# A change to a kernel

A Trainium2 kernel in raw Bass. Each change is traced through the code before it is run; then its result is given, and at the end why.

## The inputs

The reference program's inputs, by name, type and shape:

~~~text
L0_attn_a_hidden_states: float32 [2, 512, 512]
L0_attn_a_q_codes: int32 [512, 4096]
L0_attn_a_q_scales: float32 [4, 4096]
L0_attn_a_k_codes: int32 [512, 1024]
L0_attn_a_k_scales: float32 [4, 1024]
L0_attn_a_v_codes: int32 [512, 1024]
L0_attn_a_v_scales: float32 [4, 1024]
L0_attn_a_o_codes: int32 [4096, 512]
L0_attn_a_o_scales: float32 [32, 512]
L0_attn_b_Wq: float32 [512, 512]
L0_attn_b_Wk: float32 [512, 128]
L0_attn_b_Wv: float32 [512, 128]
L0_attn_b_Wo: float32 [512, 512]
L0_ffn_gate_w: float32 [8, 512]
L0_ffn_lora_A: float32 [8, 64, 512]
L0_ffn_lora_B: float32 [8, 512, 64]
~~~

## The kernel

This version passes the check below. Parts that the changes do not touch are left out, as marked.

~~~python
from contextlib import ExitStack
import numpy as np
import concourse.bass as bass
from concourse import mybir
F32 = mybir.dt.float32
F16 = mybir.dt.float16
BF16 = mybir.dt.bfloat16
I32 = mybir.dt.int32
U32 = mybir.dt.uint32
ALU = mybir.AluOpType
ACT = mybir.ActivationFunctionType
AX = mybir.AxisListType.X
P = 128
B, S, D = 2, 512, 512
TOK = B * S
NT = TOK // P
ST = S // P
KT = D // P
EPS = 1e-5
A_HEADS, KV_HEADS, A_HD = 32, 8, 128
GROUP = A_HEADS // KV_HEADS
B_HEADS, B_HD = 32, 16
B_ST = 4 * B_HD
# ... lines 24 to 26 left out
PROJ_DN = 2.0 ** -18
PROJ_DN_B = 2.0 ** -15
P_UP = 2.0 ** 15
MASKED = -1e30
S_OFF = [0, P, 3 * P, 6 * P]
TRI = 10 * P
S_BANK = [(0, 0), (1, 0), (0, P), (2, 0)]
S_ORDER = (0, 2, 1, 3)
S_PLACE = {0: 0, 2: 1, 1: 2, 3: 3}
PT_BANK = [3, 4, 7]
O_BANK = [6, 6, 6, 0, 1, 2, 6, 0]
PROJ = [("k", 0), ("q", 0), ("q", 1), ("v", 0), ("q", 2), ("q", 3), ("k", 1), ("q", 4), ("v", 1), ("q", 5), ("q", 6),
        ("q", 7)]
PROJ_BANK = [3, 4, 6, 7, 6, 6, 6, 6, 6, 6, 6, 6]
# ... lines 41 to 47 left out
T_OFF = {0: 0, 1: S, 3: S + 3 * P, 2: 2 * S}
WEIGHTS = ("lora_a", "lora_b", "b_q", "b_kv", "b_o", "gate")
W_COLS = {"lora_a": KT * EXPERTS * RANK, "lora_b": KT * D, "b_q": KT * D, "b_kv": KT * 2 * KV_HEADS * B_HD,
# ... lines 51 to 56 stand in the diff
        def sb(name, shape, dt):
            return ctx.enter_context(nc.sbuf_tensor(name, shape, dt))
        def sem(name):
            return ctx.enter_context(nc.semaphore(name))
        bank = [ctx.enter_context(nc.psum_tensor(f"bank{i}", [P, 512], F32)) for i in range(8)]
        x = sb("x", [P, NT, D], F32)
        xt_hi = sb("xt_hi", [P, KT, TOK], F16)
        xt_lo = sb("xt_lo", [P, KT, TOK], F16)
        xn = sb("xn", [P, 2, D], F32)
        ident = sb("ident", [P, P], F32)
        ident_h = sb("ident_h", [P, P], F16)
        ident_b = sb("ident_b", [P, P], BF16)
# ... lines 69 to 75 stand in the diff
        mv = sb("mv", [P, NT, 2], F32)
        rstd = sb("rstd", [P, NT], F32)
        w_hi = {n: sb(f"{n}_hi", [P, W_COLS[n]], F16) for n in WEIGHTS}
        w_lo = {n: sb(f"{n}_lo", [P, W_COLS[n]], F16) for n in WEIGHTS}
# ... lines 80 to 87 left out
        c_score_b = sb("c_score_b", [P, 2], F32)
        c_out_b = sb("c_out_b", [P, 1], F32)
        c_ffn = sb("c_ffn", [P, 1], F32)
        c_gate = sb("c_gate", [P, 1], F32)
        smax = sb("smax", [P, 2, ST], F32)
        shift = sb("shift", [P, 2, ST], F32)
# ... lines 94 to 104 stand in the diff
        qcode = sa("qcode", [P, KT, 512], I32)
        qcode_f = qcode[:].bitcast(F32)
        qscale = sa("qscale", [P, KT, 512], F32)
        kvcode = sa("kvcode", [P, 2, KT, P], I32)
        kvcode_f = kvcode[:].bitcast(F32)
        kvscale = sa("kvscale", [P, 2, KT, P], F32)
        ocode = sa("ocode", [P, GROUP, D], I32)
# ... lines 112 to 125 left out
        ctx_lo = arena[:, 6144:8192].bitcast(F16).rearrange("p (s n) -> p s n", s=8)
        k_hi = arena[:, 8192:8704].bitcast(F16).rearrange("p (s n) -> p s n", s=B)
        k_lo = arena[:, 8704:9216].bitcast(F16).rearrange("p (s n) -> p s n", s=B)
        v_hi = arena[:, 9216:9728].bitcast(F16).rearrange("p (s n) -> p s n", s=B)
        v_lo = arena[:, 9728:10240].bitcast(F16).rearrange("p (s n) -> p s n", s=B)
        raw, at = {}, 0
        for n in WEIGHTS:
            raw[n] = arena[:, at:at + W_COLS[n]]
# ... lines 134 to 147 stand in the diff
        mt_lo = sb("mt_lo", [P, 2, D], F16)
        lg = sb("lg", [P, 2, 8], F32)
        top = sb("top", [P, 2, 8], F32)
# ... lines 151 to 154 left out
        exs = sb("exs", [P, 2, 1], F32)
        exr = sb("exr", [P, 2, 1], F32)
        wgt = sb("wgt", [P, 2, 2], F32)
# ... lines 158 to 163 stand in the diff
        consts, chain, amaxq_done, amaxw_done, redq, redw, invq_done, invw_done, scn_done, whi_done, wlo_done = (
            sem(n) for n in ("consts", "chain", "amaxq_done", "amaxw_done", "redq", "redw", "invq_done",
                             "invw_done", "scn_done", "whi_done", "wlo_done"))
        ln_stat, ln_rstd, xn_ready, xt_ps, xthi_done, xt_done = (sem(n) for n in (
            "ln_stat", "ln_rstd", "xn_ready", "xt_ps", "xthi_done", "xt_done"))
        d_q, d_kv, d_o = sem("d_q"), sem("d_kv"), sem("d_o")
        wfull_done = sem("wfull_done")
        whi, w32_done, q_code, kv_code, o_code = (sem(n) for n in ("whi", "w32_done", "q_code", "kv_code", "o_code"))
        q_w, kv_w, o_w = sem("q_w"), sem("kv_w"), sem("o_w")
        proj_ps, proj_read, rot_ready, rothi_done, rot_done, vhi_done = (sem(n) for n in (
            "proj_ps", "proj_read", "rot_ready", "rothi_done", "rot_done", "vhi_done"))
        s_ps, smax_done, shift_done, exp_done, rden_done, prob_done = (sem(n) for n in (
            "s_ps", "smax_done", "shift_done", "exp_done", "rden_done", "prob_done"))
        pt_ps, pthi_done, pt_done, ctx_ps, ctxhi_done, ctx_done, o_ps, o_added = (sem(n) for n in (
            "pt_ps", "pthi_done", "pt_done", "ctx_ps", "ctxhi_done", "ctx_done", "o_ps", "o_added"))
# ... lines 179 to 189 stand in the diff
        def _(sp):
            x_in = t_in["x"].rearrange("b s d -> (b s) d").rearrange("(t p) d -> p t d", p=P)
            sp.dma_start(x[:, 0:ST, :], x_in[:, 0:ST, :]).then_inc(d_x, 16)
# ... lines 193 to 198 left out
            sp.dma_start(x[:, ST:NT, :], x_in[:, ST:NT, :]).then_inc(d_x, 16)
            for dst, src in ((ident, "ident"), (mask_f, "mask"), (cos_a, "cos_a"), (sin_a, "sin_a"),
                             (cos_b, "cos_b"), (sin_b, "sin_b")):
                sp.dma_start(dst[:], t_in[src]).then_inc(d_const, 16)
            def load_q(j):
                sp.dma_start(qcode[:], t_in["q_codes"][bass.ds(j, 1)].rearrange("o p g n -> (o p) g n")
                             ).then_inc(d_q, 16)
                sp.dma_start(qscale[:].rearrange("p g n -> p (g n)"),
                             scr["q"][bass.ds(j * 2048, 2048)].partition_broadcast(P)).then_inc(d_q, 16)
            def load_kv(j):
                for i, n in enumerate("kv"):
                    sp.dma_start(kvcode[:, i], t_in[f"{n}_codes"][bass.ds(j, 1)].rearrange("o p g n -> (o p) g n")
                                 ).then_inc(d_kv, 16)
                    sp.dma_start(kvscale[:, i].rearrange("p g n -> p (g n)"),
                                 scr[n][bass.ds(j * 512, 512)].partition_broadcast(P)).then_inc(d_kv, 16)
# ... lines 214 to 243 left out
        def _(pool):
# ... lines 245 to 248 left out
            def ln_rsqrt(c, t):
                pool.wait_ge(ln_stat, 3 * (NT * c + t) + 3)
                pool.tensor_tensor(rstd[:, t:t + 1], mv[:, t, 1:2], minus_half[:], ALU.pow).then_inc(ln_rstd, 1)
# ... lines 252 to 274 left out
            def rope_lo(j, u, dst, src):
                pool.wait_ge(rothi_done, 10 * j + u + 1)
                pool.tensor_tensor(dst, rt1[:, u % 2], src, ALU.subtract).then_inc(rot_done, 1)
# ... lines 278 to 301 left out
            pool.partition_all_reduce(pow_w[:, 0:len(WEIGHTS)], amax_w[:, 0:len(WEIGHTS)], P,
                                      bass.bass_isa.ReduceOp.max).then_inc(redw, 1)
# ... lines 304 to 312 stand in the diff
                act.wait_ge(xt_ps, NT * c + t + 1)
                act.activation(xt_hi[:, :, t * P:(t + 1) * P], bank[3 + t % 2][:].rearrange("p (k n) -> p k n", k=KT),
                               ACT.Copy, scale=X_UP).then_inc(xthi_done, 1)
            def codes(j, code, code_f, loaded, count, done):
                act.wait_ge(loaded, count)
                act.activation(code_f[:].rearrange("p a b -> p (a b)") if len(code_f.shape) == 3 else
                               code_f[:].rearrange("p i a b -> p (i a b)"),
                               code[:].rearrange("p a b -> p (a b)") if len(code.shape) == 3 else
                               code[:].rearrange("p i a b -> p (i a b)"), ACT.Copy, bias=-8.0).then_inc(done, 1)
# ... lines 322 to 327 left out
            for i, n in enumerate(WEIGHTS):
                act.activation(w_hi[n][:], raw[n], ACT.Copy, scale=inv_w[:, i:i + 1]).then_inc(whi_done, 1)
            rot_hi = [k_hi[:, i] if n == "k" else q_hi[:, i] for n, i in PROJ if n != "v"]
            def rope_hi(j, u):
                act.wait_ge(rot_ready, 10 * j + u + 1)
                act.activation(rot_hi[u], rt1[:, u % 2], ACT.Copy).then_inc(rothi_done, 1)
            def v_high(j, b):
                act.wait_ge(proj_ps, 12 * j + V_AT[b] + 1)
                act.activation(v_hi[:, b], bank[PROJ_BANK[V_AT[b]]][:], ACT.Copy, scale=PROJ_DN).then_inc(vhi_done, 1)
            def exps(n, i2, score, ready, done):
                for i in S_ORDER:
                    bk, o = S_BANK[i]
                    w = (i + 1) * P
                    c = S_PLACE[i]
                    if i != 2:
                        act.wait_ge(ready, 3 * n + bk + 1)
# ... lines 344 to 353 stand in the diff
                act.activation(ctx_hi[:, s], bank[5][:], ACT.Copy, scale=1.0 / P_UP).then_inc(ctxhi_done, 1)
            def evict(j, idx):
# ... lines 356 to 359 left out
            def group(j, last):
# ... lines 361 to 363 left out
                for s in range(8):
                    if s - 1 in LATE and PROJ[LATE[s - 1]][0] == "v":
# ... lines 366 to 372 stand in the diff
                        evict(j, LATE[s - 1])
                    exps(8 * j + s, s % 2, c_score, shift_done, exp_done)
                    if s:
                        ctx_high(j, s - 1)
                    if s == 3 and not last:
                        codes(j, kvcode, kvcode_f, d_kv, 64 * (j + 1) + 64, kv_code)
# ... lines 379 to 385 stand in the diff
                group(j, False)
            group(KV_HEADS - 1, True)
            def m_high(m, src_scale):
                act.wait_ge(mt_ps, m + 1)
                act.activation(mt_hi[:, m % 2], bank[2][:], ACT.Copy, scale=src_scale).then_inc(mthi_done, 1)
            def experts(ph):
                c = 1 + 2 * ph
                m0 = ph * 2 * NT
                for t in range(NT):
# ... lines 395 to 397 left out
                    act.activation(ex[:, t % 2], dif[:, t % 2], ACT.Exp, accum_out=exs[:, t % 2]).then_inc(ex_done, 1)
                    if t:
# ... lines 400 to 430 stand in the diff
        @block.tensor
        def _(pe):
            def three(out_ap, a_hi, a_lo, b_hi, b_lo, k, n, stop=True):
                pe.matmul(out_ap, a_hi, b_hi, start=(k == 0), stop=False)
                pe.matmul(out_ap, a_hi, b_lo, start=False, stop=False)
                return pe.matmul(out_ap, a_lo, b_hi, start=False, stop=(stop and k == n - 1))
            def ln_t(c, t):
# ... lines 438 to 441 left out
                for k in range(KT):
                    mm = pe.transpose(bank[3 + t % 2][:, k * P:(k + 1) * P], xn[:, t % 2, k * P:(k + 1) * P], ident[:])
                mm.then_inc(xt_ps, 1)
# ... lines 445 to 449 left out
            def project(j, idx):
                kind, s = PROJ[idx]
                o_ap = bank[PROJ_BANK[idx]]
# ... lines 453 to 463 left out
                if kind == "v":
                    for t in range(ST):
                        c0 = (b * ST + t) * P
                        for g in range(KT):
                            mm = three(o_ap[:, t * P:(t + 1) * P], xt_hi[:, g, c0:c0 + P], xt_lo[:, g, c0:c0 + P],
                                       wkv_hi[:, 1, g], wkv_lo[:, 1, g], g, KT)
                else:
                    for g in range(KT):
# ... lines 472 to 474 left out
                        mm = three(o_ap[:], a_hi, a_lo, xt_hi[:, g, cols], xt_lo[:, g, cols], g, KT)
                mm.then_inc(proj_ps, 1)
            def scores(j, s):
                b = s // GROUP
                pe.wait_ge(rot_done, 10 * j + ROT_AT.index(PROJ.index(("q", s))) + 1)
                for i in S_ORDER:
                    bk, o = S_BANK[i]
# ... lines 482 to 484 left out
                    o_ap = bank[bk][:, o:o + w]
                    qs = slice(i * P, (i + 1) * P)
# ... lines 487 to 489 left out
                    mm = pe.matmul(bank[bk][:, o + w - P:o + w], ident_b[:], mask_b[:], start=False, stop=True)
                    if i != 0:
                        mm.then_inc(s_ps, 1)
            def transposes(n, piece, ready, need, ps, bk, i2):
                if piece == 0:
                    pe.wait_ge(ready, need)
                for k, tiles in enumerate([(0,), (1, 3), (2,)][piece]):
                    for i in range(tiles, ST):
                        o = T_OFF[tiles] - piece * S + (i - tiles) * P
                        mm = pe.transpose(bank[bk][:, o:o + P],
                                          prob[:, i2, S_OFF[i] + tiles * P:S_OFF[i] + (tiles + 1) * P], ident[:])
                mm.then_inc(ps, 1)
# ... lines 502 to 508 left out
            def a_pv(j, s):
# ... lines 510 to 514 left out
                for kt in (0, 1, 3, 2):
                    piece = {0: 0, 1: 1, 3: 1, 2: 2}[kt]
                    pe.wait_ge(pt_done, 24 * j + 3 * s + piece + 1)
                    w = S - kt * P
                    o_ap = bank[5][:, kt * P:S]
# ... lines 520 to 523 left out
                    mm = pe.matmul(o_ap, v_lo[:, b, vs], pt_hi[:, tc], start=False, stop=(kt == 2))
                mm.then_inc(ctx_ps, 1)
            def a_out(j, t):
# ... lines 527 to 536 left out
                ts = slice((t % ST) * P, (t % ST + 1) * P)
                for hh in range(GROUP):
                    if t == ST and hh == GROUP - 1:
                        pe.wait_ge(ctx_done, 8 * j + 8)
                    mm = three(bank[O_BANK[t]][:], ctx_hi[:, b * GROUP + hh, ts], ctx_lo[:, b * GROUP + hh, ts],
# ... lines 542 to 565 left out
            def back(m, src, name):
                if m >= 1:
                    pe.wait_ge(mt_done, m)
                for k in range(KT):
                    mm = pe.transpose(bank[2][:, k * P:(k + 1) * P], src[:, k * P:(k + 1) * P], ident[:])
# ... lines 571 to 576 left out
                for k in range(KT):
                    ks = slice(k * P, (k + 1) * P)
                    mm = three(bank[6 + m % 2][:], mt_hi[:, m % 2, ks], mt_lo[:, m % 2, ks], wh[:, k], wl[:, k], k, KT)
                mm.then_inc(y_ps, 1)
            def wide(out_ap, t, name, n):
                wh = w_hi[name][:].rearrange("p (k n) -> p k n", k=KT)
                wl = w_lo[name][:].rearrange("p (k n) -> p k n", k=KT)
                ts = slice(t * P, (t + 1) * P)
                for k in range(KT):
                    mm = three(out_ap, xt_hi[:, k, ts], xt_lo[:, k, ts], wh[:, k], wl[:, k], k, KT)
                return mm
            def experts(ph):
                c = 1 + 2 * ph
                m0 = ph * 2 * NT
                for t in range(NT):
# ... lines 592 to 599 left out
                    wide(bank[t % 2][:], t, "lora_a", D).then_inc(h_ps, 1)
                    if t:
                        pe.wait_ge(hs_done, f)
                        back(m0 + t - 1, hs[:, (t - 1) % 2], "lora_b")
# ... lines 604 to 668 stand in the diff
            experts(1)
        @block.vector
        def _(dve):
# ... lines 672 to 678 left out
            def power_of_two(value, inv, n, red, done):
# ... lines 680 to 685 left out
                dve.reciprocal(inv[:, 0:n], value[:, 0:n]).then_inc(red, 1)
                dve.wait_ge(red, 4)
                dve.tensor_scalar(inv[:, 0:n], inv[:, 0:n], W_UP, None, ALU.mult).then_inc(done, 1)
                dve.wait_ge(done, 1)
            def ln_stats(c, t):
# ... lines 691 to 695 left out
                dve.tensor_scalar(mv[:, t, 1:2], mv[:, t, 1:2], EPS, None, ALU.add).then_inc(ln_stat, 1)
# ... lines 697 to 754 left out
            dve.tensor_scalar(c_score_b[:, 1:2], c_score_b[:, 0:1], -k_b, None, ALU.mult).then_inc(chain, 1)
            dve.wait_ge(chain, 15)
            dve.tensor_scalar(c_score_b[:, 0:1], c_score_b[:, 0:1], k_b, None, ALU.mult).then_inc(chain, 1)
            dve.wait_ge(chain, 16)
            def rope(j, u, idx):
# ... lines 760 to 763 left out
                ps = bank[PROJ_BANK[idx]]
                dve.tensor_tensor(rt2[0:h, u % 2], ps[h:P], sin_a[h:P], ALU.mult)
                dve.tensor_tensor(rt2[h:P, u % 2], ps[0:h], sin_a[0:h], ALU.mult)
                dve.tensor_tensor(rt1[:, u % 2], ps[:], cos_a[:], ALU.mult).then_inc(proj_read, 1)
            def v_low(j, b):
                dve.wait_ge(vhi_done, 2 * j + b + 1)
                dve.scalar_tensor_tensor(out=v_lo[:, b], in0=bank[PROJ_BANK[V_AT[b]]][:], scalar=PROJ_DN,
                                         in1=v_hi[:, b], op0=ALU.mult, op1=ALU.subtract).then_inc(proj_read, 1)
            def row_max(n, i2, ps, own, done, score):
                for bk, places in enumerate(((0, 1), (2,), (3,))):
                    dve.wait_ge(ps, 3 * n + bk + 1)
                    for c in places:
                        i = S_ORDER[c]
                        o = S_BANK[i][1]
                        dve.tensor_reduce(smax[:, i2, c:c + 1], bank[bk][:, o:o + (i + 1) * P], AX,
                                          ALU.max).then_inc(own, 1)
                    c0, c1 = places[0], places[-1] + 1
# ... lines 781 to 792 stand in the diff
                dve.reciprocal(rden[:, s % 2], rsum[:, s % 2]).then_inc(rden_done, 1)
                dve.wait_ge(rden_done, n + 1)
                for i in range(ST):
# ... lines 796 to 798 left out
                    dve.tensor_scalar(pr, pr, rden[:, s % 2, c:c + 1], P_UP, ALU.mult, ALU.mult).then_inc(prob_done, 1)
            def ctx_low(j, s):
                dve.wait_ge(ctxhi_done, 8 * j + s + 1)
                dve.scalar_tensor_tensor(out=ctx_lo[:, s], in0=bank[5][:], scalar=1.0 / P_UP, in1=ctx_hi[:, s],
                                         op0=ALU.mult, op1=ALU.subtract).then_inc(ctx_done, 1)
            def o_add(j, t):
                dve.wait_ge(o_ps, NT * j + t + 1)
                dve.scalar_tensor_tensor(out=x[:, t], in0=bank[O_BANK[t]][:], scalar=c_out[:, 0:1], in1=x[:, t],
                                         op0=ALU.mult, op1=ALU.add).then_inc(o_added, 1)
# ... lines 808 to 812 left out
            with dve.Fori(0, KV_HEADS) as j:
                for idx in range(HEAD):
                    read(j, idx)
                for s in range(8):
# ... lines 817 to 823 stand in the diff
                        o_add(j, O_MID[s])
                    normalise(j, s)
                    if s:
                        ctx_low(j, s - 1)
                    if s in LATE:
                        read(j, LATE[s])
# ... lines 830 to 836 stand in the diff
                    o_add(j, t)
            def gate(ph, t):
                f = NT * ph + t
                i2 = t % 2
                g0 = 7 * f
                dve.wait_ge(g_ps, f + 1)
                dve.tensor_copy(lg[:, i2], bank[5][:, 0:EXPERTS]).then_inc(lg_done, 1)
                dve.wait_ge(lg_done, f + 1)
                dve.max(top[:, i2], lg[:, i2]).then_inc(gch, 1)
# ... lines 846 to 848 left out
                dve.max_index(topi[:, i2], top[:, i2], lg[:, i2]).then_inc(gch, 1)
                dve.wait_ge(gch, g0 + 2)
                dve.tensor_copy(topf[:, i2], topi[:, i2]).then_inc(gch, 1)
                dve.wait_ge(ex_done, f + 1)
                dve.reciprocal(exr[:, i2], exs[:, i2]).then_inc(gch, 1)
                dve.wait_ge(gch, g0 + 4)
                dve.tensor_scalar(wgt[:, i2], ex[:, i2], exr[:, i2], None, ALU.mult).then_inc(gch, 1)
# ... lines 856 to 861 left out
                dve.tensor_tensor(wfull[:, i2], oh0[:, i2], oh1[:, i2], ALU.add).then_inc(wfull_done, 1)
# ... lines 863 to 867 left out
            def m_low(m, scale):
                dve.wait_ge(mthi_done, m + 1)
                dve.scalar_tensor_tensor(out=mt_lo[:, m % 2], in0=bank[2][:], scalar=scale, in1=mt_hi[:, m % 2],
                                         op0=ALU.mult, op1=ALU.subtract).then_inc(mt_done, 1)
            def y_add(m, t, factor):
                dve.wait_ge(y_ps, m + 1)
                dve.scalar_tensor_tensor(out=x[:, t], in0=bank[6 + m % 2][:], scalar=factor[:, 0:1], in1=x[:, t],
                                         op0=ALU.mult, op1=ALU.add).then_inc(y_added, 1)
                dve.wait_ge(y_added, m + 1)
            def experts(ph, after):
# ... lines 878 to 890 left out
                m_low(m0 + NT - 1, PROJ_DN_B)
# ... lines 892 to 894 left out
            dve.wait_ge(o_added, NT * KV_HEADS)
            for t in range(NT):
# ... lines 897 to 973 stand in the diff
                ln_stats(3, t)
            experts(1, None)
def constants():
    pos = np.arange(S, dtype=np.float32)
    inv = (np.float32(1.0) / np.float32(10000.0) ** (np.arange(0, A_HD, 2, dtype=np.float32) / np.float32(A_HD)))
    f = pos[:, None] * inv.astype(np.float32)[None, :]
    cos, sin = np.cos(f).T.astype(np.float32), np.sin(f).T.astype(np.float32)
    cos_a = np.concatenate([cos, cos]) * np.float32(PROJ_DN)
    sin_a = np.concatenate([sin, -sin]) * np.float32(PROJ_DN)
    theta, factor, hi, lo, ctx_len = 500000.0, 32.0, 4.0, 1.0, 1024
    idx = np.arange(0, B_HD, 2, dtype=np.float32) / np.float32(B_HD)
    freq = np.float32(1.0 / (2.0 * np.pi)) * (np.float32(theta) ** (-idx)).astype(np.float32)
    scaled = np.where(freq < lo / ctx_len, freq / np.float32(factor), freq)
    smooth = np.clip((ctx_len * freq - np.float32(lo)) / np.float32(hi - lo), 0.0, 1.0).astype(np.float32)
    mid = (1 - smooth) * (freq / np.float32(factor)) + smooth * freq
# ... lines 989 to 999 stand in the diff
    a = {n: np.asarray(v) for n, v in inputs.items()}
    pre = "L0_attn_a_"
    tiles = lambda w: w.reshape(KT, P, -1).transpose(1, 0, 2).reshape(P, -1)
    def even_odd(w, heads):
        return w.reshape(-1, heads, A_HD // 2, 2).swapaxes(2, 3).reshape(w.shape)
    def by_group(w):
        return w.reshape(KT, P, KV_HEADS, -1).transpose(2, 1, 0, 3)
# ... lines 1007 to 1009 left out
    qs, ks = even_odd(a[pre + "q_scales"], A_HEADS), even_odd(a[pre + "k_scales"], KV_HEADS)
# ... lines 1011 to 1032 left out
~~~

## The check

Each version is built for the chip and then run in the instruction-level simulator with its race detector on. The run must end, and the outputs must be finite and agree with the reference within bounds. A version can fail by a data race, a semaphore race, a deadlock, NaN or inf, wrong values, a read of memory that it has not written, or a refusal by the build. The simulator fills memory that was never written with NaN and refuses most reads of bytes that still belong to an earlier tile.

## Change 1, to the kernel above

~~~diff
--- before.py
+++ after.py
@@ -51,6 +51,8 @@
           "b_o": KT * D, "gate": KT * EXPERTS}
 QUANT = ("q", "k", "v", "o")
 QUANT_COLS = {"q": P, "k": P // 4, "v": P // 4, "o": P}
+def T_BANK(unit):
+    return (2, 7)[unit % 2]
 def build(nc, t_in, out):
     ctx = ExitStack()
     with ctx:
@@ -69,7 +71,7 @@
         mask_f = sb("mask_f", [P, P], F32)
         mask_b = sb("mask_b", [P, P], BF16)
         cos_b = sb("cos_b", [P, ST, B_HD // 2], F32)
-        sin_b = sb("sin_b", [P, ST, B_HD // 2], F32)
+        sin_b = sb("sin_b", [P, ST, 2, B_HD // 2], F32)
         iota_e = sb("iota_e", [P, EXPERTS], F32)
         minus_half = sb("minus_half", [P, 1], F32)
         bn = sb("bn", [P, NT, 6], F32)
@@ -94,11 +96,11 @@
         rsum = sb("rsum", [P, 2, ST], F32)
         rden = sb("rden", [P, 2, ST], F32)
         prob = sb("prob", [P, 2, TRI], F32)
-        pt_hi = sb("pt_hi", [P, TRI], F16)
-        pt_lo = sb("pt_lo", [P, TRI], F16)
         a_ctx = ExitStack()
         def sa(name, shape, dt):
             return a_ctx.enter_context(nc.sbuf_tensor(name, shape, dt))
+        pt_hi = sa("pt_hi", [P, TRI], F16)
+        pt_lo = sa("pt_lo", [P, TRI], F16)
         cos_a = sa("cos_a", [P, S], F32)
         sin_a = sa("sin_a", [P, S], F32)
         scn = sa("scn", [P, sum(QUANT_COLS.values())], F32)
@@ -134,14 +136,10 @@
             at += W_COLS[n]
         assert at <= 10 * 1024
         a_ctx.close()
-        r1 = sb("r1", [P, D], F32)
-        r2 = sb("r2", [P, D], F32)
-        rot = sb("rot", [P, D], F32)
-        q_stack = sb("q_stack", [P, NT, B_HEADS * B_ST], F16)
-        k_stack = sb("k_stack", [P, NT, KV_HEADS * 2 * B_ST], F16)
+        qt_b = sb("qt_b", [P, B_HEADS // 2, TOK], F16)
+        kt_b = sb("kt_b", [P, KV_HEADS, 2, TOK], F16)
         bv_hi = sb("bv_hi", [P, NT, KV_HEADS * B_HD], F16)
         bv_lo = sb("bv_lo", [P, NT, KV_HEADS * B_HD], F16)
-        qkt = sb("qkt", [P, 6, S], F16)
         ctx_b = sb("ctx_b", [P, NT, D], F32)
         hs = sb("hs", [P, 2, D], F32)
         mt_hi = sb("mt_hi", [P, 2, D], F16)
@@ -158,6 +156,18 @@
         oh0 = sb("oh0", [P, 2, 8], F32)
         oh1 = sb("oh1", [P, 2, 8], F32)
         wfull = sb("wfull", [P, 2, 8], F32)
+        stage = ExitStack()
+        def staged(name, shape, dt):
+            return stage.enter_context(nc.sbuf_tensor(name, shape, dt))
+        rq1 = staged("rq1", [P, 2, D], F32)
+        rq2 = staged("rq2", [P, 2, D], F32)
+        rk1 = staged("rk1", [P, 2, P], F32)
+        rk2 = staged("rk2", [P, 2, P], F32)
+        q_stack = staged("q_stack", [P, 2, B_HEADS * B_ST], F16)
+        k_stack = staged("k_stack", [P, 2, KV_HEADS * B_ST], F16)
+        stage.close()
+        ptb_hi = sb("ptb_hi", [P, 2, TRI], F16)
+        ptb_lo = sb("ptb_lo", [P, 2, TRI], F16)
         scr = {n: nc.dram_tensor(f"scales_{n}", (P * QUANT_COLS[n],), F32).ap() for n in QUANT}
         d_const, d_x, d_scale, d_raw, d_scr, d_out = (sem(n) for n in (
             "d_const", "d_x", "d_scale", "d_raw", "d_scr", "d_out"))
@@ -179,11 +189,12 @@
         g_ps, lg_done, dif_done, ex_done, gch, h_ps, hs_done, mt_ps, mthi_done, mt_done, y_ps, y_added = (
             sem(n) for n in ("g_ps", "lg_done", "dif_done", "ex_done", "gch", "h_ps", "hs_done", "mt_ps",
                              "mthi_done", "mt_done", "y_ps", "y_added"))
-        bq_ps, bkv_ps, bch, bq_rot, bk_rot, bqhi, bkhi, bvhi, bqlo, bkvlo = (sem(n) for n in (
-            "bq_ps", "bkv_ps", "bch", "bq_rot", "bk_rot", "bqhi", "bkhi", "bvhi", "bqlo", "bkvlo"))
-        bt_ps, bt_done, bs_ps, bsmax, bshift, bexp, brden, bpt_ps, bpthi, bpt, bctx_ps, bctx = (sem(n) for n in (
-            "bt_ps", "bt_done", "bs_ps", "bsmax", "bshift", "bexp", "brden", "bpt_ps", "bpthi", "bpt",
-            "bctx_ps", "bctx"))
+        bq_ps, bkv_ps, bq_mul, bk_mul, bq_rot, bk_rot, bq_hi, bk_hi, bv_hi_done, bq_lo, bk_lo, bv_lo_done = (
+            sem(n) for n in ("bq_ps", "bkv_ps", "bq_mul", "bk_mul", "bq_rot", "bk_rot", "bq_hi", "bk_hi",
+                             "bv_hi_done", "bq_lo", "bk_lo", "bv_lo_done"))
+        zeros_done, bt_ps, bt_act, bt_dve = (sem(n) for n in ("zeros_done", "bt_ps", "bt_act", "bt_dve"))
+        bs_ps, bsmax, bshift, bexp, brden, bpt_ps, bpthi, bpt, bctx_ps, bctx = (sem(n) for n in (
+            "bs_ps", "bsmax", "bshift", "bexp", "brden", "bpt_ps", "bpthi", "bpt", "bctx_ps", "bctx"))
         block = ctx.enter_context(nc.Block())
         N_CONST = 6
         @block.sync
@@ -304,9 +315,24 @@
             with pool.Fori(0, KV_HEADS - 1) as j:
                 group(j, False)
             group(KV_HEADS - 1, True)
-            for c in range(1, 4):
-                for t in range(NT):
-                    ln_rsqrt(c, t)
+            for t in range(NT):
+                ln_rsqrt(1, t)
+            pool.memset(kt_b[:], 0.0).then_inc(zeros_done, 1)
+            for t in range(NT):
+                ln_rsqrt(2, t)
+            for t in range(NT):
+                i2 = t % 2
+                pool.wait_ge(bq_mul, t + 1)
+                pool.tensor_tensor(rq1[:, i2], rq1[:, i2], rq2[:, i2], ALU.add).then_inc(bq_rot, 1)
+                pool.wait_ge(bk_mul, t + 1)
+                pool.tensor_tensor(rk1[:, i2], rk1[:, i2], rk2[:, i2], ALU.add).then_inc(bk_rot, 1)
+                pool.wait_ge(bq_hi, t + 1)
+                st = q_stack[:, i2].rearrange("p (h e a d) -> p h e a d", h=B_HEADS, e=2, a=2)
+                rq = rq1[:, i2].rearrange("p (h d) -> p h d", d=B_HD).unsqueeze(2)
+                pool.tensor_tensor(st[:, :, :, 1], rq.broadcast_to([P, B_HEADS, 2, B_HD]), st[:, :, :, 0],
+                                   ALU.subtract).then_inc(bq_lo, 1)
+            for t in range(NT):
+                ln_rsqrt(3, t)
         @block.scalar
         def _(act):
             def ln_hi(c, t):
@@ -344,10 +370,10 @@
                     act.activation(prob[:, i2, S_OFF[i]:S_OFF[i] + w], bank[bk][:, o:o + w], ACT.Exp,
                                    bias=shift[:, i2, c:c + 1], scale=score[:, 0:1],
                                    accum_out=rsum[:, i2, c:c + 1]).then_inc(done, 1)
-            def pt_high(base, piece, ps, done, scale):
+            def pt_high(base, piece, ps, done, scale, pt):
                 w = S if piece < 2 else 2 * P
                 act.wait_ge(ps, base + piece + 1)
-                act.activation(pt_hi[:, piece * S:piece * S + w], bank[PT_BANK[piece]][:, 0:w], ACT.Copy,
+                act.activation(pt[:, piece * S:piece * S + w], bank[PT_BANK[piece]][:, 0:w], ACT.Copy,
                                scale=scale).then_inc(done, 1)
             def ctx_high(j, s):
                 act.wait_ge(ctx_ps, 8 * j + s + 1)
@@ -366,7 +392,7 @@
                         evict(j, LATE[s - 1])
                     if s:
                         for piece in range(3):
-                            pt_high(24 * j + 3 * (s - 1), piece, pt_ps, pthi_done, 1.0)
+                            pt_high(24 * j + 3 * (s - 1), piece, pt_ps, pthi_done, 1.0, pt_hi)
                     if s - 1 in MID:
                         evict(j, MID[s - 1])
                     if s - 1 in LATE and PROJ[LATE[s - 1]][0] != "v":
@@ -379,7 +405,7 @@
                     if s == 4 and not last:
                         codes(j, qcode, qcode_f, d_q, 32 * (j + 1) + 32, q_code)
                 for piece in range(3):
-                    pt_high(24 * j + 21, piece, pt_ps, pthi_done, 1.0)
+                    pt_high(24 * j + 21, piece, pt_ps, pthi_done, 1.0, pt_hi)
                 ctx_high(j, 7)
             act.wait_ge(wlo_done, len(WEIGHTS))
             with act.Fori(0, KV_HEADS - 1) as j:
@@ -400,31 +426,54 @@
                         m_high(m0 + t - 1, PROJ_DN_B)
                 m_high(m0 + NT - 1, PROJ_DN_B)
             experts(0)
+            def stack_high(t):
+                i2 = t % 2
+                act.wait_ge(bq_rot, t + 1)
+                st = q_stack[:, i2].rearrange("p (h e a d) -> p h e a d", h=B_HEADS, e=2, a=2)
+                rq = rq1[:, i2].rearrange("p (h d) -> p h d", d=B_HD).unsqueeze(2)
+                act.activation(st[:, :, :, 0], rq.broadcast_to([P, B_HEADS, 2, B_HD]), ACT.Copy).then_inc(bq_hi, 1)
+                act.wait_ge(bk_rot, t + 1)
+                st = k_stack[:, i2].rearrange("p (h e a d) -> p h e a d", h=KV_HEADS, e=2, a=2)
+                rk = rk1[:, i2].rearrange("p (h d) -> p h d", d=B_HD).unsqueeze(2)
+                act.activation(st[:, :, 0], rk.broadcast_to([P, KV_HEADS, 2, B_HD]), ACT.Copy).then_inc(bk_hi, 1)
+                act.wait_ge(bkv_ps, t + 1)
+                act.activation(bv_hi[:, t], bank[5 + t % 2][:, P:2 * P], ACT.Copy, scale=PROJ_DN_B).then_inc(bv_hi_done, 1)
+            def stack_out(t):
+                ts = slice(t * P, (t + 1) * P)
+                for w in range(2):
+                    act.wait_ge(bt_ps, 5 * t + w + 1)
+                    act.activation(qt_b[:, 4 * w:4 * w + 4, ts],
+                                   bank[T_BANK(5 * t + w)][:].rearrange("p (c n) -> p c n", c=4),
+                                   ACT.Copy).then_inc(bt_act, 1)
+                act.wait_ge(bt_ps, 5 * t + 5)
+                if t == 0:
+                    act.wait_ge(zeros_done, 1)
+                h = P // 2
+                kt = kt_b[:].rearrange("p (c e) f n -> p c e f n", e=2)
+                for e in range(2):
+                    for f in range(2):
+                        last = act.activation(
+                            kt[f * h:(f + 1) * h, :, e, f, ts],
+                            bank[T_BANK(5 * t + 4)][e * h:(e + 1) * h].rearrange("p (c n) -> p c n", c=4), ACT.Copy)
+                last.then_inc(bt_act, 1)
             for t in range(NT):
                 ln_hi(2, t)
-                qs = q_stack[:, t].rearrange("p (h a d) -> p h a d", h=B_HEADS, a=4)
-                ks = k_stack[:, t].rearrange("p (h u a d) -> p h u a d", h=KV_HEADS, u=2, a=4)
-                act.wait_ge(bq_rot, t + 1)
-                src = rot[:].rearrange("p (h d) -> p h d", d=B_HD)
-                for a in (0, 2):
-                    act.activation(qs[:, :, a], src, ACT.Copy).then_inc(bqhi, 1)
-                act.wait_ge(bk_rot, t + 1)
-                src = rot[:, 0:P].rearrange("p (h d) -> p h d", d=B_HD)
-                for u in range(2):
-                    for a in (0, 1):
-                        act.activation(ks[:, :, u, a], src, ACT.Copy).then_inc(bkhi, 1)
-                act.wait_ge(bkv_ps, t + 1)
-                act.activation(bv_hi[:, t], bank[5 + t % 2][:, P:2 * P], ACT.Copy, scale=PROJ_DN_B).then_inc(bvhi, 1)
-            with act.Fori(0, KV_HEADS) as j:
-                for u in range(6):
-                    act.wait_ge(bt_ps, 6 * j + u + 1)
-                    act.activation(qkt[:, u], bank[3 + u % 2][:], ACT.Copy).then_inc(bt_done, 1)
-                for s in range(9):
-                    if s:
+                if t:
+                    stack_out(t - 1)
+                stack_high(t)
+            stack_out(NT - 1)
+            def b_group(j, first):
+                for s in range(8):
+                    n = 8 * j + s
+                    if not (first and s == 0):
                         for piece in range(3):
-                            pt_high(24 * j + 3 * (s - 1), piece, bpt_ps, bpthi, P_UP)
-                    if s < 8:
-                        exps(8 * j + s, s % 2, c_score_b, bshift, bexp)
+                            pt_high(3 * n - 3, piece, bpt_ps, bpthi, P_UP, ptb_hi[:, (s - 1) % 2])
+                    exps(n, s % 2, c_score_b, bshift, bexp)
+            b_group(0, True)
+            with act.Fori(1, KV_HEADS) as j:
+                b_group(j, False)
+            for piece in range(3):
+                pt_high(3 * (8 * KV_HEADS - 1), piece, bpt_ps, bpthi, P_UP, ptb_hi[:, 1])
             for t in range(NT):
                 m_high(NT + t, 1.0 / P_UP)
             experts(1)
@@ -604,65 +653,92 @@
                 pe.wait_ge(hs_done, NT * ph + NT)
                 back(m0 + NT - 1, hs[:, (NT - 1) % 2], "lora_b")
             experts(0)
+            def stack_t(t):
+                for w in range(5):
+                    bk = bank[T_BANK(5 * t + w)]
+                    if w == 0:
+                        pe.wait_ge(bq_lo, t + 1)
+                    if w == 4:
+                        pe.wait_ge(bk_lo, t + 1)
+                    if w == 0 and t:
+                        pe.wait_ge(bt_dve, 2 * t)
+                    if w == 1 and t:
+                        pe.wait_ge(bt_act, 3 * t)
+                    if w == 2 or w == 3:
+                        pe.wait_ge(bt_act, 3 * t + w - 1)
+                    if w == 4:
+                        pe.wait_ge(bt_dve, 2 * t + 1)
+                    for c in range(4):
+                        src = (q_stack[:, t % 2, (4 * w + c) * P:(4 * w + c + 1) * P] if w < 4 else
+                               k_stack[:, t % 2, c * P:(c + 1) * P])
+                        mm = pe.matmul(bk[:, c * P:(c + 1) * P], src, ident_h[:], start=True, stop=True)
+                    mm.then_inc(bt_ps, 1)
             for t in range(NT):
                 ln_t(2, t)
                 pe.wait_ge(xt_done, NT * 2 + t + 1)
                 if t >= 2:
-                    pe.wait_ge(bq_rot, t - 1)
+                    pe.wait_ge(bq_mul, t - 1)
                 wide(bank[t % 2][:], t, "b_q", D).then_inc(bq_ps, 1)
                 if t >= 2:
-                    pe.wait_ge(bkvlo, 5 * (t - 1))
+                    pe.wait_ge(bv_lo_done, t - 1)
                 wide(bank[5 + t % 2][:, 0:2 * P], t, "b_kv", 2 * P).then_inc(bkv_ps, 1)
-            pe.wait_ge(bqlo, 2 * NT)
-            pe.wait_ge(bkvlo, 5 * NT)
-            def b_scores(j, s):
+                if t:
+                    stack_t(t - 1)
+            stack_t(NT - 1)
+            pe.wait_ge(bt_act, 3 * NT)
+            pe.wait_ge(bt_dve, 2 * NT)
+            pe.wait_ge(bv_lo_done, NT)
+            def b_scores(j, s, first):
                 hh, b = s // B, s % B
-                rows = slice((hh % 2) * B_ST, (hh % 2 + 1) * B_ST)
-                qt = qkt[rows, hh // 2 * B + b]
-                kk = qkt[rows, 4 + b]
+                n = 8 * j + s
                 for i in S_ORDER:
                     bk, o = S_BANK[i]
                     w = (i + 1) * P
-                    if i != 2 and s:
-                        pe.wait_ge(bexp, 4 * (8 * j + s - 1) + bk + 2)
-                    pe.matmul(bank[bk][:, o:o + w], qt[:, i * P:(i + 1) * P], kk[:, 0:w], start=True, stop=False)
+                    if i != 2 and not (first and s == 0):
+                        pe.wait_ge(bexp, 4 * n - 4 + bk + 2)
+                    pe.matmul(bank[bk][:, o:o + w],
+                              qt_b[:, bass.ds(2 * j + hh // 2, 1), b * S + i * P:b * S + (i + 1) * P].rearrange(
+                                  "p o n -> p (o n)"),
+                              kt_b[:, bass.ds(j, 1), hh % 2, b * S:b * S + w].rearrange("p o n -> p (o n)"),
+                              start=True, stop=False)
                     mm = pe.matmul(bank[bk][:, o + w - P:o + w], ident_b[:], mask_b[:], start=False, stop=True)
                     if i != 0:
                         mm.then_inc(bs_ps, 1)
-            def b_pv(j, s):
-                hh, b = s // B, s % B
-                if s:
-                    pe.wait_ge(bctx, 8 * j + s)
-                pe.wait_ge(bpt, 24 * j + 3 * s + 3)
+            def b_transposes(n, i2, first):
+                for piece in range(3):
+                    if not first:
+                        pe.wait_ge(bpt, 3 * n - 3 + piece + 1)
+                    transposes(n, piece, bexp, 4 * n + 4, bpt_ps, PT_BANK[piece], i2)
+            def b_pv(j, s, first):
+                b = s % B
+                n = 8 * j + s
+                if not first:
+                    pe.wait_ge(bctx, n)
+                pe.wait_ge(bpt, 3 * n + 3)
                 vc = bass.ds(j * B_HD, B_HD)
+                hi, lo = ptb_hi[:, s % 2], ptb_lo[:, s % 2]
                 for i in range(ST):
                     o_ap = bank[5][:, i * B_HD:(i + 1) * B_HD]
                     for kt in range(i + 1):
                         tc = slice(T_OFF[kt] + (i - kt) * P, T_OFF[kt] + (i - kt + 1) * P)
                         vh, vl = bv_hi[:, b * ST + kt, vc], bv_lo[:, b * ST + kt, vc]
-                        mm = three(o_ap, pt_hi[:, tc], pt_lo[:, tc], vh, vl, kt, i + 1)
+                        mm = three(o_ap, hi[:, tc], lo[:, tc], vh, vl, kt, i + 1)
                 mm.then_inc(bctx_ps, 1)
-            with pe.Fori(0, KV_HEADS) as j:
-                for u in range(6):
-                    if u >= 2:
-                        pe.wait_ge(bt_done, 6 * j + u - 1)
-                    for t in range(ST):
-                        if u < 4:
-                            src = q_stack[:, (u % 2) * ST + t, bass.ds(j * (GROUP * B_ST) + (u // 2) * P, P)]
-                        else:
-                            src = k_stack[:, (u % 2) * ST + t, bass.ds(j * P, P)]
-                        mm = pe.matmul(bank[3 + u % 2][:, t * P:(t + 1) * P], src, ident_h[:], start=True, stop=True)
-                    mm.then_inc(bt_ps, 1)
-                pe.wait_ge(bt_done, 6 * j + 6)
-                for s in range(9):
-                    if s < 8:
-                        b_scores(j, s)
-                    if s:
-                        for piece in range(3):
-                            if s > 1:
-                                pe.wait_ge(bpt, 24 * j + 3 * (s - 2) + piece + 1)
-                            transposes(s - 1, piece, bexp, 4 * (8 * j + s - 1) + 4, bpt_ps, PT_BANK[piece], (s - 1) % 2)
-                        b_pv(j, s - 1)
+            def b_group(j, first):
+                for s in range(8):
+                    b_scores(j, s, first)
+                    if not (first and s == 0):
+                        b_transposes(8 * j + s - 1, (s - 1) % 2, first and s == 1)
+                    if s >= 2:
+                        b_pv(j, s - 2, first and s == 2)
+                    elif not first:
+                        b_pv(j - 1, s + 6, False)
+            b_group(0, True)
+            with pe.Fori(1, KV_HEADS) as j:
+                b_group(j, False)
+            b_transposes(8 * KV_HEADS - 1, 1, False)
+            b_pv(KV_HEADS - 1, 6, False)
+            b_pv(KV_HEADS - 1, 7, False)
             pe.wait_ge(bctx, 8 * KV_HEADS)
             for t in range(NT):
                 back(NT + t, ctx_b[:, t], "b_o")
@@ -781,12 +857,12 @@
                     dve.wait_ge(own, 4 * n + c1)
                     dve.tensor_scalar(shift[:, i2, c0:c1], smax[:, i2, c0:c1], score[:, 1:2], None,
                                       ALU.mult).then_inc(done, 1)
-            def pt_low(base, piece, hi_done, done, scale):
+            def pt_low(base, piece, hi_done, done, scale, hi, lo):
                 w = S if piece < 2 else 2 * P
                 c = slice(piece * S, piece * S + w)
                 dve.wait_ge(hi_done, base + piece + 1)
-                dve.scalar_tensor_tensor(out=pt_lo[:, c], in0=bank[PT_BANK[piece]][:, 0:w], scalar=scale,
-                                         in1=pt_hi[:, c], op0=ALU.mult, op1=ALU.subtract).then_inc(done, 1)
+                dve.scalar_tensor_tensor(out=lo[:, c], in0=bank[PT_BANK[piece]][:, 0:w], scalar=scale, in1=hi[:, c],
+                                         op0=ALU.mult, op1=ALU.subtract).then_inc(done, 1)
             def normalise(j, s):
                 n = 8 * j + s
                 dve.wait_ge(exp_done, 4 * n + 4)
@@ -817,7 +893,7 @@
                     row_max(8 * j + s, s % 2, s_ps, smax_done, shift_done, c_score)
                     if s:
                         for piece in range(3):
-                            pt_low(24 * j + 3 * (s - 1), piece, pthi_done, pt_done, 1.0)
+                            pt_low(24 * j + 3 * (s - 1), piece, pthi_done, pt_done, 1.0, pt_hi, pt_lo)
                     if s in MID:
                         read(j, MID[s])
                     if s in O_MID:
@@ -830,7 +906,7 @@
                     if s in O_LATE:
                         o_add(j, O_LATE[s])
                 for piece in range(3):
-                    pt_low(24 * j + 21, piece, pthi_done, pt_done, 1.0)
+                    pt_low(24 * j + 21, piece, pthi_done, pt_done, 1.0, pt_hi, pt_lo)
                 o_add(j, 3)
                 ctx_low(j, 7)
                 for t in range(ST, NT):
@@ -897,77 +973,80 @@
                 ln_stats(1, t)
             experts(0, 2)
             H2 = B_HD // 2
-            ch = [0]
-            def b_rope(src, n, t):
-                heads = n // B_HD
+            def rope_products(src, o1, o2, t):
+                heads = src.shape[1] // B_HD
                 cs = cos_b[:, t % ST].unsqueeze(1)
-                sn = sin_b[:, t % ST].unsqueeze(1)
                 s4 = src.rearrange("p (h a d) -> p h a d", a=2, d=H2)
-                o1 = r1[:, 0:n].rearrange("p (h d) -> p h d", d=H2)
-                o2 = r2[:, 0:n].rearrange("p (h a d) -> p h a d", a=2, d=H2)
-                dve.tensor_tensor(o1, src.rearrange("p (h d) -> p h d", d=H2),
-                                  cs.broadcast_to([P, 2 * heads, H2]), ALU.mult).then_inc(bch, 1)
-                dve.tensor_tensor(o2[:, :, 0], s4[:, :, 1], sn.broadcast_to([P, heads, H2]), ALU.mult).then_inc(bch, 1)
-                dve.tensor_tensor(o2[:, :, 1], s4[:, :, 0], sn.broadcast_to([P, heads, H2]), ALU.mult).then_inc(bch, 1)
-                ch[0] += 3
-                dve.wait_ge(bch, ch[0])
-                a1 = r1[:, 0:n].rearrange("p (h a d) -> p h a d", a=2, d=H2)
-                rr = rot[:, 0:n].rearrange("p (h a d) -> p h a d", a=2, d=H2)
-                dve.tensor_tensor(rr[:, :, 0], a1[:, :, 0], o2[:, :, 0], ALU.subtract).then_inc(bch, 1)
-                last = dve.tensor_tensor(rr[:, :, 1], a1[:, :, 1], o2[:, :, 1], ALU.add)
-                ch[0] += 1
-                return last
+                v2 = o2.rearrange("p (h a d) -> p h a d", a=2, d=H2)
+                for a in range(2):
+                    sn = sin_b[:, t % ST, a].unsqueeze(1)
+                    dve.tensor_tensor(v2[:, :, a], s4[:, :, 1 - a], sn.broadcast_to([P, heads, H2]), ALU.mult)
+                return dve.tensor_tensor(o1.rearrange("p (h d) -> p h d", d=H2), src.rearrange("p (h d) -> p h d", d=H2),
+                                         cs.broadcast_to([P, 2 * heads, H2]), ALU.mult)
+            def kv_low(t):
+                dve.wait_ge(bk_hi, t + 1)
+                st = k_stack[:, t % 2].rearrange("p (h e a d) -> p h e a d", h=KV_HEADS, e=2, a=2)
+                rk = rk1[:, t % 2].rearrange("p (h d) -> p h d", d=B_HD).unsqueeze(2)
+                dve.tensor_tensor(st[:, :, 1], rk.broadcast_to([P, KV_HEADS, 2, B_HD]), st[:, :, 0],
+                                  ALU.subtract).then_inc(bk_lo, 1)
+                dve.wait_ge(bv_hi_done, t + 1)
+                dve.scalar_tensor_tensor(out=bv_lo[:, t], in0=bank[5 + t % 2][:, P:2 * P], scalar=PROJ_DN_B,
+                                         in1=bv_hi[:, t], op0=ALU.mult, op1=ALU.subtract).then_inc(bv_lo_done, 1)
+            def stack_out(t):
+                for w in range(2, 4):
+                    dve.wait_ge(bt_ps, 5 * t + w + 1)
+                    dve.tensor_copy(qt_b[:, 4 * w:4 * w + 4, t * P:(t + 1) * P],
+                                    bank[T_BANK(5 * t + w)][:].rearrange("p (c n) -> p c n", c=4)).then_inc(bt_dve, 1)
             ln_norm(2, 0)
             for t in range(NT):
                 ln_lo(2, t)
                 if t + 1 < NT:
                     ln_norm(2, t + 1)
-                qs = q_stack[:, t].rearrange("p (h a d) -> p h a d", h=B_HEADS, a=4)
-                ks = k_stack[:, t].rearrange("p (h u a d) -> p h u a d", h=KV_HEADS, u=2, a=4)
+                if t:
+                    kv_low(t - 1)
                 dve.wait_ge(bq_ps, t + 1)
+                if t >= 2:
+                    dve.wait_ge(bq_lo, t - 1)
+                rope_products(bank[t % 2][:], rq1[:, t % 2], rq2[:, t % 2], t).then_inc(bq_mul, 1)
+                dve.wait_ge(bkv_ps, t + 1)
+                rope_products(bank[5 + t % 2][:, 0:P], rk1[:, t % 2], rk2[:, t % 2], t).then_inc(bk_mul, 1)
                 if t:
-                    dve.wait_ge(bkvlo, 5 * t)
-                b_rope(bank[t % 2][:], D, t).then_inc(bq_rot, 1)
-                dve.wait_ge(bq_rot, t + 1)
-                src = rot[:].rearrange("p (h d) -> p h d", d=B_HD)
-                dve.wait_ge(bqhi, 2 * t + 2)
-                for a in (1, 3):
-                    last = dve.tensor_tensor(qs[:, :, a], src, qs[:, :, a - 1], ALU.subtract)
-                    last.then_inc(bqlo, 1)
-                dve.wait_ge(bqlo, 2 * t + 2)
-                dve.wait_ge(bkv_ps, t + 1)
-                b_rope(bank[5 + t % 2][:, 0:P], P, t).then_inc(bk_rot, 1)
-                dve.wait_ge(bk_rot, t + 1)
-                src = rot[:, 0:P].rearrange("p (h d) -> p h d", d=B_HD)
-                dve.wait_ge(bkhi, 4 * t + 4)
-                for u in range(2):
-                    for a in (2, 3):
-                        dve.tensor_tensor(ks[:, :, u, a], src, ks[:, :, u, a - 2], ALU.subtract).then_inc(bkvlo, 1)
-                dve.wait_ge(bvhi, t + 1)
-                dve.scalar_tensor_tensor(out=bv_lo[:, t], in0=bank[5 + t % 2][:, P:2 * P], scalar=PROJ_DN_B,
-                                         in1=bv_hi[:, t], op0=ALU.mult, op1=ALU.subtract).then_inc(bkvlo, 1)
+                    stack_out(t - 1)
+            kv_low(NT - 1)
+            stack_out(NT - 1)
             def b_ctx(j, s):
                 hh, b = s // B, s % B
                 n = 8 * j + s
                 dve.wait_ge(bctx_ps, n + 1)
-                dve.wait_ge(brden, n + 1)
                 dve.tensor_tensor(ctx_b[:, b * ST:(b + 1) * ST, bass.ds(j * (GROUP * B_HD) + hh * B_HD, B_HD)
                                         ].rearrange("p (u v) d -> p u v d", u=2),
                                   bank[5][:, 0:ST * B_HD].rearrange("p (u v d) -> p u v d", u=2, v=2),
                                   rden[:, s % 2].rearrange("p (v u) -> p u v", u=2).unsqueeze(3)
                                   .broadcast_to([P, 2, 2, B_HD]), ALU.mult).then_inc(bctx, 1)
-            with dve.Fori(0, KV_HEADS) as j:
-                for s in range(9):
-                    if s < 8:
-                        row_max(8 * j + s, s % 2, bs_ps, bsmax, bshift, c_score_b)
-                    if s:
-                        for piece in range(3):
-                            pt_low(24 * j + 3 * (s - 1), piece, bpthi, bpt, P_UP)
-                    if s < 8:
-                        dve.wait_ge(bexp, 4 * (8 * j + s) + 4)
-                        dve.reciprocal(rden[:, s % 2], rsum[:, s % 2]).then_inc(brden, 1)
-                    if s:
-                        b_ctx(j, s - 1)
+            def b_low(n, i2):
+                for piece in range(3):
+                    pt_low(3 * n, piece, bpthi, bpt, P_UP, ptb_hi[:, i2], ptb_lo[:, i2])
+            def b_group(j, first):
+                for s in range(8):
+                    n = 8 * j + s
+                    row_max(n, s % 2, bs_ps, bsmax, bshift, c_score_b)
+                    if not (first and s == 0):
+                        b_low(n - 1, (s - 1) % 2)
+                    if s >= 2:
+                        b_ctx(j, s - 2)
+                    elif not first:
+                        b_ctx(j - 1, s + 6)
+                    if not (first and s < 2):
+                        dve.wait_ge(bctx, n - 1)
+                    dve.wait_ge(bexp, 4 * n + 4)
+                    dve.reciprocal(rden[:, s % 2], rsum[:, s % 2]).then_inc(brden, 1)
+                    dve.wait_ge(brden, n + 1)
+            b_group(0, True)
+            with dve.Fori(1, KV_HEADS) as j:
+                b_group(j, False)
+            b_low(8 * KV_HEADS - 1, 1)
+            b_ctx(KV_HEADS - 1, 6)
+            b_ctx(KV_HEADS - 1, 7)
             for t in range(NT):
                 m_low(NT + t, 1.0 / P_UP)
                 y_add(NT + t, t, c_out_b)
@@ -989,11 +1068,12 @@
     freq = np.where((freq >= lo / ctx_len) & (freq <= hi / ctx_len), mid, scaled).astype(np.float32)
     phase = (np.float32(2.0 * np.pi) * pos)[:, None] * freq[None, :]
     table = lambda a: np.ascontiguousarray(
-        (a.astype(np.float32) * np.float32(PROJ_DN_B)).reshape(ST, P, B_HD // 2).transpose(1, 0, 2))
+        (a.astype(np.float32) * np.float32(PROJ_DN_B)).reshape(ST, P, -1).transpose(1, 0, 2))
+    sin_b = table(np.concatenate([-np.sin(phase), np.sin(phase)], axis=1)).reshape(P, ST, 2, B_HD // 2)
     i = np.arange(P)
     mask = np.where(i[None, :] <= i[:, None], 0.0, MASKED).astype(np.float32)
     return {"ident": np.eye(P, dtype=np.float32), "mask": mask, "cos_a": cos_a.astype(np.float32),
-            "sin_a": sin_a.astype(np.float32), "cos_b": table(np.cos(phase)), "sin_b": table(np.sin(phase))}
+            "sin_a": sin_a.astype(np.float32), "cos_b": table(np.cos(phase)), "sin_b": sin_b}
 def kernel(**inputs):
     import concourse.bacc as bacc
     from concourse.bass_utils import run_bass_kernel_spmd
~~~

### Trace

1. The diff, hunk by hunk.
 - `T_BANK` alternates banks 2 and 7. `sin_b` grows to `[P, ST, 2, 8]`.
 - `pt_hi` and `pt_lo` move into `a_ctx`.
 - `qt_b` and `kt_b` replace `r1`, `r2`, `rot`, the whole-sequence stacks and `qkt`.
 - A `stage` scope holds `rq1`, `rq2`, `rk1`, `rk2`, `q_stack`, `k_stack`. `ptb_hi` and `ptb_lo` follow its close.
 - Semaphores are renamed, four more in all.
 - Pool gains the `kt_b` memset, the rotary sums and the low half of q.
 - ACT gains `stack_high`, `stack_out`, `b_group`. `pt_high` takes its target.
 - PE gains `stack_t`, and attention B runs its PV two steps late.
 - DVE gains `rope_products`, `kv_low`, `stack_out`, `b_low`, and a later `b_ctx`.
 - The `sin_b` table carries its sign.

2. Space. After `a_ctx.close()`: 32768 + 32768 for `qt_b` and `kt_b`, 4096 for `bv_*`, 16384 `ctx_b`, 4096 `hs`, 4096 `mt_*`, and 4096+4096+1024+1024+8192+2048 = 20480 staged, together 114688 plus small tiles. The printed outer buffers are about 87 KB (`x` 16384, `xt_*` 16384, `xn` 4096, weights near 37000, `prob` 10240, small ones). The sum is near 202 KB, against about 208 KiB. Lines 80 to 87 are left out, so the exact total cannot be formed; after `a_ctx.close()` the margin is over 5 KiB unless they are large.

3. Can the early memset of `kt_b` hit live attention A data? It lies over former `a_ctx` bytes. Pool reaches it after `ln_rsqrt(1, 7)`, which waits `ln_stat` 48. DVE raises that after `dve.wait_ge(o_added, NT * KV_HEADS)`. The last o_add follows the last `o_ps` matmul, behind every PE read of those bytes, and the Trainium skill (TensorE) has matmuls completing in program order. ACT's and Pool's products feed those matmuls. The same chain covers `pt_hi` and `pt_lo` under `qt_b`. Closed.

4. Is `kt_b` zeroed before it is filled? ACT runs `if t == 0: act.wait_ge(zeros_done, 1)` before its first write. The memset covers all of `kt_b`, so the halves never filled read as zero.

5. Rotary values. The old code gave x0·cos − x1·sin and x1·cos + x0·sin. The new `v2[:, :, a]` = `s4[:, :, 1 - a]` × `sin_b[.., a]` with −sin at a=0 and +sin at a=1, added by Pool. The table goes [512,16] → (4,128,16) → transposed → (128,4,2,8), which matches. Each product has one PSUM and one SBUF input, and Pool touches SBUF only.

6. Stack layout. q rows per head are hi, lo, hi, lo (`st[:, :, :, 0]` and `1`). k rows are hi, hi, lo, lo (`st[:, :, 0]` and `1`). The 64-row product is all four terms. A q block of 128 holds heads 2·blk and 2·blk+1. Head 4j+hh is block 2j+hh//2, half hh%2. `kt[f*h:(f+1)*h, :, e, f, ts]` takes rows e·64 of column block c, head 2c+e, into `kt_b[.., 2c+e, f]` on half f. The score uses f = hh%2, and the other half contributes zero. Values agree.

7. Banks 2 and 7 in `stack_t`. Unit 5t+w reuses the bank of unit 5t+w−2.
 - w=0: previous is (t−1, w=3), DVE, count 2t; the wait is `2 * t`.
 - w=1: previous is (t−1, w=4), ACT, count 3t; it matches.
 - w=2 and 3: ACT counts 3t+1 and 3t+2; `3 * t + w - 1` matches.
 - w=4: DVE count 2t+1; it matches.
 For t=0, the experts' reads of banks 2 and 7 precede DVE's rope(0), hence `bq_lo` 1. Closed.

8. Do ACT and DVE collide in bank 5+t%2? ACT reads V after `bk_rot` t+1, which follows `bk_mul` t+1, after DVE's K reads. DVE reads V after `bv_hi_done`. PE rewrites at t after `bv_lo_done` t−1, the read for t−2. No overlap.

9. Double-buffered stages.
 - `rq1` slot at t: DVE waits `bq_lo` t−1, so Pool and ACT finished t−2.
 - `rk1`: `kv_low(t-2)` already waited `bk_hi` t−1, after Pool's sum, and its own read on DVE is covered by the wait of `kv_low(t-1)` for `bk_hi` t, which follows `bk_mul` t, issued on DVE after that read.
 - `q_stack` and `k_stack`: ACT's `stack_out(t-1)` waits `bt_ps` 5t, so PE finished t−2 before `stack_high(t)`; Pool and DVE low writes wait on its increments.

10. Is there a cycle? At t=1 PE issues wide(1), then `stack_t(0)`. w=0 needs Pool's `bq_lo` 1, which follows ACT `stack_high(0)`. w=2 needs ACT w=0. w=4 needs `bk_lo` 1 from DVE `kv_low(0)`, placed before rope(1), and `bt_dve` 1 after rope(1), whose `bq_ps` 2 and `bkv_ps` 2 PE has already issued. ACT's `stack_out(0)` precedes `stack_high(1)`. `ln_norm(2, 2)` is DVE's second action at t=1, so PE's `ln_t(2)` is not held. Middle t=4: wide needs `bv_lo_done` 3 from `kv_low(2)` at DVE t=3. Last: `stack_t(7)` w=0 waits `bt_dve` 14, from `stack_out(6)` at DVE t=7. No cycle.

11. Entry into attention B. PE waits `bt_act` 24, `bt_dve` 16, `bv_lo_done` 8. That covers `qt_b`, `kt_b`, `bv_*`, banks 2, 5, 6, 7, and banks 0 and 1 through DVE's earlier rope reads. The four K evictions share one increment on the last; the skill's PSUM page calls ScalarE's queue strict FIFO.

12. `ptb_hi` spans 5120 bytes and `ptb_lo` 5120, exactly `rq1`, `rq2`, `rk1`, `rk2`. Their last readers raise `bq_lo` 8 and `bk_lo` 8, awaited in `stack_t(7)`. ACT's first write waits `bpt_ps` 1, later on PE.

13. Attention B, step n.
 - Scores wait `bexp` 4n−4+2, 3, 4 for banks 0, 1, 2. The exps order 0, 2, 1, 3 releases them at 2, 3, 4.
 - ACT writes `prob[n%2]` after the shift for scores n, which PE issued after transposes n−2.
 - `pt_high(n-1)` writes slot (n−1)%2, last read by PV n−3. PE ran PV n−3 at step n−1, before transposes n−1, which ACT awaits. `ptb_lo` follows through `bpthi`.
 - Transposes n−1 wait `bpt` 3n−6+piece+1, the count from `b_low(n-2)`.
 - PV n−2 waits `bctx` n−2, from `b_ctx(n-3)` at DVE step n−1, and `bpt` 3n−3.

14. `rden`: `b_ctx(n-2)` reads slot n%2, then `dve.wait_ge(bctx, n - 1)` precedes the reciprocal. The removed `brden` wait in `b_ctx` now follows the reciprocal. `rsum[n%2]` is rewritten only after a shift that DVE issues past reciprocal n−2.

15. Trips. n=0: scores only. n=1: transposes 0 with no wait, on free banks. n=2: PV 0 with no wait. n=8 (j=1, s=0): transposes 7 and `b_pv(0, 6)`. After n=63: transposes 63 wait `bpt` 187 to 189, from `b_low(62)`; PV 62 and 63 wait `bctx` 62 and 63. DVE and ACT tails match. `bctx` ends at 64, as `back` requires.

16. Weighing. No step left a fault. The riskiest new access is ACT's `ptb_hi` write over PV n−3's slot, closed by `act.wait_ge(ps, base + piece + 1)` with PE's order. The remaining doubt is the unprinted space lines and the builder's treatment of `j - 1` offsets. The forecast is that the version should pass.

Verdict before the run: it passes the check (chance of passing: 87 in 100).

### Result

The version passed the check.

## Why change 1 passed

A near version failed with a data race:

~~~text
RaceCondition: Serialization hazard (Pool instruction with Q7 core 4 writing SBUF partitions 64-79 then Pool instruction with Q7 core 0 writing SBUF partitions 64-79): the earlier instruction is Pool instruction #435 and engine Pool is only synchronized with Pool instructions through #427 when the current instruction issues; two Q7 cores both reading, or both writing, the same 16 SBUF partitions at the same time can corrupt data and hang the Pool engine (seen on trn2 hardware). Make the Pool engine wait for the earlier instruction's completion before it issues the current one.
Earlier instruction:
[cut]
~~~

From that version to this one:

~~~diff
--- before.py
+++ after.py
@@ -318,6 +318,5 @@
             for t in range(NT):
                 ln_rsqrt(1, t)
-            pool.memset(kt_b[P // 2:P, :, 0], 0.0).then_inc(zeros_done, 1)
-            pool.memset(kt_b[0:P // 2, :, 1], 0.0).then_inc(zeros_done, 1)
+            pool.memset(kt_b[:], 0.0).then_inc(zeros_done, 1)
             for t in range(NT):
                 ln_rsqrt(2, t)
@@ -449,5 +448,5 @@
                 act.wait_ge(bt_ps, 5 * t + 5)
                 if t == 0:
-                    act.wait_ge(zeros_done, 2)
+                    act.wait_ge(zeros_done, 1)
                 h = P // 2
                 kt = kt_b[:].rearrange("p (c e) f n -> p c e f n", e=2)
@@ -1038,4 +1037,6 @@
                     elif not first:
                         b_ctx(j - 1, s + 6)
+                    if not (first and s < 2):
+                        dve.wait_ge(bctx, n - 1)
                     dve.wait_ge(bexp, 4 * n + 4)
                     dve.reciprocal(rden[:, s % 2], rsum[:, s % 2]).then_inc(brden, 1)
~~~

The riskiest place is the zeroing of `kt_b` on Pool, directly behind eight `ln_rsqrt(1, t)` calls with no wait between. The line that holds is `pool.memset(kt_b[:], 0.0).then_inc(zeros_done, 1)`. It starts at partition 0, as the preceding write to `rstd[:, t:t + 1]` does, so each Q7 core keeps its own 16 partitions across both instructions, and no two cores write the same ones.

The near version began with `kt_b[P // 2:P, :, 0]`. Cores are counted from the operand's start partition, so core 0 wrote partitions 64-79, which core 4 writes in a 128-partition instruction starting at 0. The message names exactly these cores. Its pair is likely the last `ln_rsqrt(1, t)` write, #435, followed by that memset: Pool was synchronized only through #427. The rule comes from the message. The GPSIMD page supports it: consecutive Pool instructions are no barrier between cores.

One memset gives one increment, and `act.wait_ge(zeros_done, 1)` matches it, so ACT fills `kt_b` only after zeroing.

The near version also lacked `dve.wait_ge(bctx, n - 1)` before the reciprocal into `rden[:, s % 2]`. That wait covers the read by `b_ctx` n-2; its absence alone is not run. The pass settles nothing about the chip.

The trace in hindsight. Steps 3 and 4 cleared the memset for stale data and for ACT's order, but no step compared Q7 cores with the neighbouring Pool instruction, the risk the near version met. Step 14 did close the other added wait: `b_ctx` n-2 brings `bctx` to n-1.

Step 15 is false twice. "transposes 0 with no wait": only the `bpt` wait is skipped; piece 0 still waits `bexp` 4. "PV 0 with no wait": only the `bctx` wait is skipped; `bpt` 3 is awaited.

Step 2 rested partly on left-out lines. The result settles its doubt about space and step 16's doubt about `j - 1` offsets.

To carry over. When a Pool instruction is added, compare its operands' start partitions, reads with reads and writes with writes, with those of the Pool instructions still unfinished before it: a write starting at 64 after a full-height write puts a different Q7 core on the same 16 partitions unless Pool waits for the earlier completion.
